# A change to a kernel

A Trainium2 kernel in raw Bass. Each change is traced through the code before it is run; then its result is given, and at the end why.

## The inputs

The reference program's inputs, by name, type and shape:

~~~text
x: float32 [32, 32, 512]
ctx_1024: float32 [32, 257, 512]
mask_1x1xSxS2_ik0: int32 [1, 1, 32, 257]
L0_xattn_Wq: float32 [512, 512]
L0_xattn_bq: float32 [512]
L0_xattn_Wk: float32 [512, 512]
L0_xattn_bk: float32 [512]
L0_xattn_Wv: float32 [512, 512]
L0_xattn_bv: float32 [512]
L0_xattn_Wo: float32 [512, 512]
L0_xattn_bo: float32 [512]
L0_attn_Wq: float32 [512, 512]
L0_attn_bq: float32 [512]
L0_attn_Wk: float32 [512, 512]
L0_attn_bk: float32 [512]
L0_attn_Wv: float32 [512, 512]
L0_attn_bv: float32 [512]
L0_ffn_W1: float32 [8, 512, 2048]
L0_ffn_W2: float32 [8, 2048, 512]
L0_ffn_Wg: float32 [512, 8]
L0_ffn_bg: float32 [8]
~~~

## The kernel

This version passes the check below. Parts that the changes do not touch are left out, as marked.

~~~python
from contextlib import ExitStack
from itertools import count
import concourse.bass as bass
from concourse import mybir
F32 = mybir.dt.float32
F16 = mybir.dt.float16
I32 = mybir.dt.int32
U32 = mybir.dt.uint32
ALU = mybir.AluOpType
ACT = mybir.ActivationFunctionType
AX_X = mybir.AxisListType.X
P = 128
B, S, D = 32, 32, 512
# ... lines 14 to 16 left out
KC = D // P
HC = P // DK
T = B * S
NT = T // P
# ... lines 21 to 24 left out
HALF_SUM_STEPS = {2: 0, 5: 1, 8: 2}
LAST_ROWS = 4 * PB * (D // P)
LM = 256
# ... lines 28 to 33 stand in the diff
CAPS = (160, 160, 160, 160, 136, 112, 136, 120)
STATIC = 2
RANK_AT = (0, 1, 2, 3, 4, 7, 5, 6)
PARTS = [2 if cap > P else 1 for cap in CAPS]
LEAN = PARTS.count(1)
ROUNDS = 1 - (min(CAPS) - T) // CAP
PIECES = 8
NF = D // 2
HT = NT // 2
EPS = 1e-5
SX = 2.0 ** 8
SW = 2.0 ** 12
# ... lines 46 to 49 left out
SF = 2.0 ** 8
SG = 2.0 ** 6
# ... lines 52 to 55 left out
def perceiver_block(nc, i, out):
    ctx = ExitStack()
    with ctx:
# ... lines 59 to 62 left out
        banks = [ctx.enter_context(nc.psum_tensor(f"bank{n}", [P, 512], F32)) for n in range(8)]
        BA, BB, BC, BD, BE, BF, BG, BH = banks
        PROJ_BANKS = (BA, BB, BE)
        SCORE_BANKS = (BC, BD, BF, BH)
# ... lines 67 to 92 left out
            def take(self, shape, dt, parts=P):
                v = view(self.at, shape, dt, parts)
                self.at += -(-size(shape, dt) // 32) * 32
                assert self.at <= self.end, (self.at, self.end)
                return v
        keep = Region(0, 28 * KB)
        x_tok = keep.take([NT, D], F32)
# ... lines 100 to 106 left out
        var_eps = keep.take([NT], F32)
        minus_half = keep.take([NT], F32)
        shift = keep.take([NT], F32)
        rstd = keep.take([NT], F32)
        score_sums = keep.take([PAIRS], F32)
        sums_scaled = keep.take([PAIRS], F32)
        recip = keep.take([PAIRS], F32)
        bk_scaled = keep.take([KC], F32)
# ... lines 115 to 121 stand in the diff
        slot_iota = keep.take([CAP], F32)
        tri16 = keep.take([P], F16)
        ones16 = keep.take([P], F16)
        wg_stage = keep.take([KC, E], F32)
        wg_hl = [keep.take([KC, E], F16) for _ in range(2)]
        bg_bc = keep.take([E], F32)
# ... lines 128 to 132 left out
        logits, is_max, score, slot_of = (keep.take([NT, E], F32) for _ in range(4))
# ... lines 134 to 139 left out
        counts, expert_rank, sorted_counts, order_f = (keep.take([E], F32) for _ in range(4))
        order = keep.take([E], I32)
        place, pair_table = (keep.take([E, E], F32) for _ in range(2))
        ids_table = keep.take([E, 2, E], F32)
        ids_sum = keep.take([E, 2], F32)
        ids_by_expert = [keep.take([E, 2], F32), keep.take([E, 2], F32, parts=CB), keep.take([E, 2], F32)]
        token_cap = keep.take([NT], F32)
        more_rounds = keep.take([1], I32)
# ... lines 148 to 156 stand in the diff
        wk_off = xa.at
        wk = [xa.take([KC, D], F16) for _ in range(2)]
        wv = [xa.take([KC, D], F16) for _ in range(2)]
        wo_off = xa.at
        wo = [xa.take([KC, D], F16) for _ in range(2)]
        attT = [xa.take([KC, T], F16) for _ in range(2)]
        lnT = attT
        stage_off = xa.at
        ctx_stage = [xa.take([KC, PB * LM], F32) for _ in range(2)]
# ... lines 166 to 220 left out
        spec = [[fa.take([KC, D], F32) for _ in range(2)] for _ in range(3)]
# ... lines 222 to 248 left out
        l2_f = xhat1
        l2_hl = [[view(wk_off + (half * 2 + n) * 4 * KB, [HT, D], F16) for n in range(2)] for half in range(2)]
        def l2_tile(n, t):
            return l2_hl[t // HT][n][:, t % HT]
# ... lines 253 to 262 left out
        vlast_stored vl_landed last_zero last_f32 last_f16 p_last_ready pt_landed0 pt_landed1
        fill_ready first_hi first_lo bv_hi bv_lo bk_done ln_var ln_rstd ln_out tr_ps tr_hi tr_free w_hi w_lo bq_done q_ps q_f32 q_hi q_lo ctxl_split last_ps last_hi last_lo
        x_biased proj_ps proj_hi proj_free split_hi split_lo s_ps s_free exp_done
# ... lines 266 to 272 stand in the diff
        def proj_bank(n):
            return PROJ_BANKS[n % 3]
        pv_rows = BG[:].rearrange("p (c b h q) -> p c b h q", b=PB, c=KC, h=2)
# ... lines 276 to 282 left out
        def ln1T_tile(n, t):
            return ln1T[t // HT][n][:, :, t % HT * P:(t % HT + 1) * P]
# ... lines 285 to 288 left out
        def _(sp):
# ... lines 290 to 293 left out
            sp.dma_start(x_tok[:, 0:2], i["x_t"][:, 0:2]).then_inc(s["x_landed0"], 16)
            sp.dma_start(x_tok[:, 2:HT], i["x_t"][:, 2:HT]).then_inc(s["x_landed1"], 16)
# ... lines 296 to 303 left out
            sp.dma_start(x_tok[:, HT:NT], i["x_t"][:, HT:NT]).then_inc(s["x_landed2"], 16)
            sp.dma_start(ctxl_stage, i["ctx_last"]).then_inc(s["ctxl_landed"], 16)
            sp.dma_start(ab_stage, i["ab"]).then_inc(s["ab_landed"], 16)
# ... lines 307 to 335 left out
            for m in range(STEPS):
# ... lines 337 to 339 left out
                if m == 1:
# ... lines 341 to 343 left out
                    for src, dst in ((i["slot_iota"], slot_iota), (i["tri16"], tri16), (i["ones16"], ones16),
# ... lines 345 to 348 left out
                        sp.dma_start(dst, src).then_inc(s["gate_landed"], 16)
# ... lines 350 to 368 left out
            for k in range(PIECES - 1):
                sp.wait_ge(s["e_lo"], from_zero(k - 3))
# ... lines 371 to 383 stand in the diff
                if k == 4:
                    sp.wait_ge(s["l2_stored"], 64)
                    sp.wait_ge(s["xs_done"], 2)
                load_piece(1, 1, k)
            def expert_pieces(n, at):
                e = sp.value_load(order[0:1, bass.ds(at, 1)], min_val=0, max_val=E - 1)
                for k in range(PIECES):
                    sp.wait_ge(s["e_lo"], n * PIECES + (k - 7))
                    load_piece(n, e, k)
            sp.wait_ge(s["routed"], 1)
# ... lines 394 to 402 left out
        def _(pool):
            g = nc.gpsimd
            def power(n):
                ts = slice(LN_GROUPS[n][0], LN_GROUPS[n][-1] + 1)
                pool.wait_ge(s["ln_var"], n + 1)
                g.tensor_tensor(rstd[:, ts], var_eps[:, ts], minus_half[:, ts], ALU.pow).then_inc(s["ln_rstd"], 1)
# ... lines 409 to 424 left out
            def last_keys(m, b):
# ... lines 426 to 428 left out
                g.tensor_tensor(p_last_f[:, js], sm[:, js, LM], recip[:, js], ALU.mult).then_inc(s["last_f32"], 1)
# ... lines 430 to 511 left out
            def l2_lo(t):
                pool.wait_ge(s["l2_hi"], t + 1)
                g.tensor_tensor(l2_tile(1, t), l2_f[:, t, :], l2_tile(0, t), ALU.subtract).then_inc(s["l2_lo"], 1)
            for n in range(2, 5):
                power(n)
            pool.wait_ge(s["unbound"], 4)
            for t in LN_GROUPS[4]:
# ... lines 519 to 526 stand in the diff
            def scatter(n, e):
                for part in range(parts_of(n)):
                    if part == 0 and parts_of(n) == 2:
# ... lines 530 to 538 left out
            def gather_tokens(n, e):
                for part in range(parts_of(n)):
                    g.indirect_dma_start(out=x_rows[part], out_offset=None, in_=i["l2_dram"],
                                         in_offset=bass.IndirectOffsetOnAxis(ap=ids[part][:, e, 0:1].bitcast(U32), axis=0)
                                         ).then_inc(s["x_rows_landed"], 16)
            def expert(n, e):
                if e + 1 < E:
                    if is_first(n - e) and e + 1 == STATIC:
                        pool.wait_ge(s["ids_sorted"], 9)
                        pool.sem_inc(s["pool_waits"], 1)
                    pool.wait_ge(s["xt_ps"], n)
# ... lines 550 to 553 left out
                else:
                    pool.wait_ge(s["x2_stored"], 16)
# ... lines 556 to 559 left out
            def round_(r, first=False):
                if first:
                    pool.wait_ge(s["ids_done"], 1)
                else:
                    pool.wait_ge(s["ids_sorted"], r * 9 + 9)
# ... lines 565 to 570 left out
            pool.wait_ge(s["l2_stored"], 64)
            round_(0, True)
            pool.wait_ge(s["routed"], 1)
# ... lines 574 to 579 left out
        def _(act):
            a = nc.scalar
            def hi(dst, src, scale):
                return a.activation(dst, src, ACT.Copy, scale=scale)
# ... lines 584 to 602 left out
            def query(n):
# ... lines 604 to 606 left out
                a.activation(q_f[n % 2], Q_BANKS[n][:], ACT.Identity, bias=bq_scaled[:, c:c + 1],
                             scale=1.0 / SW).then_inc(s["q_f32"], 1)
            def exp(m, b):
                act.wait_ge(s["s_free"], m * PAIRS + KC + b * KC)
                for j in range(b * KC, b * KC + KC):
                    a.activation(sm[:, j, :], sm[:, j, :], ACT.Exp, bias=neg_max[:, j:j + 1],
                                 scale=-1.0, accum_out=score_sums[:, j:j + 1]
# ... lines 614 to 679 left out
            def step(st, par, landed, cur=True, nxt=True, mixing=None):
# ... lines 681 to 689 left out
                def v_hi(t):
                    if cur:
                        act.wait_ge(s["proj_ps"], n0 + 5 + t)
                        hi(v_hl[0][:, t, :], proj_bank(KC + t)[:], SX / SK).then_inc(s["proj_hi"], 1)
                    else:
                        fold_hi(8 + t)
                def attention_hi():
                    act.wait_ge(s["pv_ps"], st * 2)
                    hi(att_st[0], pv_rows, 1.0 / SP_).then_inc(s["pv_hi"], 1)
# ... lines 699 to 704 left out
                if nxt:
                    act.wait_ge(s[f"ctx_landed{1 - par}"], landed)
                    hi(ctx_hl[1 - par][0], ctx_stage[1 - par], SC).then_inc(s["split_hi"], 1)
# ... lines 708 to 711 left out
                if st - 2 in OUT_STEPS:
                    n = OUT_STEPS.index(st - 2)
                    act.wait_ge(s[f"wo_landed{n}"], 16)
                    hi(wo[0][:, 2 * n:2 * n + 2], wo_stage, SW).then_inc(s["w_hi"], 1)
# ... lines 716 to 730 left out
                    attention_hi()
            for st in range(1, STEPS - 1):
                step(st, st % 2, (st + 1) // 2 * 16 + 16 * (st % 2 == 0), mixing=mixing_of(st))
# ... lines 734 to 740 stand in the diff
                hi(w_hl[k][0], e_stage[at], SG if k < 4 else S2).then_inc(s["e_hi"], 1)
# ... lines 742 to 751 stand in the diff
                a.activation(l2T[:, t].rearrange("p h c x -> p (h c x)"), (BG, BH)[t % 2][:].bitcast(F16), ACT.Copy
                             ).then_inc(s["lt_done"], 1)
            for n, (m, c, half) in enumerate(SPEC_ORDER):
                if n == 6:
                    tokens_hi(ln1T_tile, NT, 1)
                act.wait_ge(s["spec_ps"], n + 1)
                a.activation(spec[m][half][:, c, :], (BC, BD)[n % 2][:], ACT.Identity,
                             bias=dft_bias[:, c, m:m + 1], scale=1.0 / (SX * SF)).then_inc(s["spec_done"], 1)
                if n in EARLY_PIECES:
                    piece_hi(0, EARLY_PIECES.index(n))
                if n == 18:
                    act.wait_ge(s["gate_landed"], 16 * 10)
                    hi(wg_hl[0], wg_stage, SG).then_inc(s["wg_split"], 1)
# ... lines 765 to 787 stand in the diff
                    act.wait_ge(s["h_ps"], n * 8 + k + 1)
                    act.wait_ge(s["h_lo"], from_zero(n * 8 + k - 3))
                    a.activation(hid_f[k % 4][:, :, slots],
                                 H_BANKS[k % 4][:, 0:2 * CAP].rearrange("p (c x) -> p c x", c=2)[:, :, slots],
                                 ACT.Gelu_apprx_tanh, scale=1.0 / (SX * SG)).then_inc(s["gelu_done"], 1)
                    act.wait_ge(s["gelu_done"], n * 8 + k + 1)
                    hi(hid_hl[0][:, 2 * k:2 * k + 2, slots], hid_f[k % 4][:, :, slots], SH).then_inc(s["h_hi"], 1)
# ... lines 795 to 817 left out
            act.wait_ge(s["routed"], 1)
# ... lines 819 to 825 left out
        def _(dve):
            v = nc.vector
            chain = count(1)
            def lo(dst, src, scale, h):
                return v.scalar_tensor_tensor(dst, src, scale, h, ALU.mult, ALU.subtract)
            def variances(ts, scale=1.0):
                for t in ts:
                    last = v.bn_aggr(mean_var[:, t, :], stats[:, t, :])
                last.then_inc(s["chain_dve"], 1)
                dve.wait_ge(s["chain_dve"], next(chain))
                v.tensor_scalar(var_eps[:, ts[0]:ts[-1] + 1], mean_var[:, ts[0]:ts[-1] + 1, 1], EPS, scale, ALU.add,
                                ALU.mult).then_inc(s["ln_var"], 1)
            def normalise(n, dst):
                dve.wait_ge(s["ln_rstd"], n + 1)
                for t in LN_GROUPS[n]:
                    v.tensor_scalar(dst[:, t, :], x_tok[:, t, :], mean_var[:, t, 0:1], rstd[:, t:t + 1],
                                    ALU.subtract, ALU.mult).then_inc(s["ln_out"], 1)
# ... lines 843 to 871 left out
            def scores(st, j):
                bank = SCORE_BANKS[j % 4]
# ... lines 874 to 980 left out
            def step(st, par, cur=True, nxt=True, mixing=None):
# ... lines 982 to 1012 left out
                if st - 2 in OUT_STEPS:
                    n = OUT_STEPS.index(st - 2)
                    dve.wait_ge(s["w_hi"], 3 + n)
                    lo(wo[1][:, 2 * n:2 * n + 2], wo_stage, SW, wo[0][:, 2 * n:2 * n + 2]).then_inc(s["w_lo"], 1)
# ... lines 1017 to 1045 left out
            def x1(t):
                dve.wait_ge(s["wo_ps"], t + 1)
                v.scalar_tensor_tensor(x_tok[:, t, :], (BE, BF, BA, BB)[t % 4][:], 1.0 / (SX * SW), x_tok[:, t, :],
                                       ALU.mult, ALU.add).then_inc(s["x1_done"], 1)
# ... lines 1050 to 1054 left out
            last.then_inc(s["chain_dve"], 1)
            dve.wait_ge(s["chain_dve"], next(chain))
            variances(LN_GROUPS[2])
            x1(HT)
            normalise(2, xhat1)
            x1(HT + 1)
            x1(HT + 2)
            tokens_lo(ln1T_tile, NT, range(HT))
            last = x1(HT + 3)
            last.then_inc(s["chain_dve"], 1)
# ... lines 1065 to 1070 stand in the diff
            rr, ii, ri, ir = (bind_sums[:, n] for n in range(4))
            a1, a2, b2 = (lhs_bind[:, n] for n in range(3))
            def bind(half, parity):
                bs = slice(half * (B // 2), (half + 1) * (B // 2))
                k_, v_ = (spec[m][half][:, 2 * parity:2 * parity + 2] for m in (1, 2))
                by_batch = prod.rearrange("p r (b q) -> p r b q", q=S)
                done = BIND_PRODUCTS[half][parity]
                dve.wait_ge(s["spec_done"], BIND_SPECTRA[half][parity])
                v.tensor_tensor(prod, k_, v_, ALU.mult).then_inc(s["products"], 1)
                dve.wait_ge(s["products"], done + 1)
                v.reduce_sum(bind_sums[:, 0:2, parity, bs], by_batch, AX_X).then_inc(s["products"], 1)
                dve.wait_ge(s["products"], done + 2)
                v.tensor_tensor(prod[:, 0], k_[:, 0], v_[:, 1], ALU.mult)
                v.tensor_tensor(prod[:, 1], k_[:, 1], v_[:, 0], ALU.mult).then_inc(s["products"], 1)
                dve.wait_ge(s["products"], done + 3)
                v.reduce_sum(bind_sums[:, 2:4, parity, bs], by_batch, AX_X).then_inc(s["products"], 1)
# ... lines 1087 to 1091 left out
                if parity == 0:
                    last.then_inc(s["chain_dve"], 1)
                    dve.wait_ge(s["chain_dve"], next(chain))
# ... lines 1095 to 1098 left out
                last.then_inc(s["chain_dve"], 1)
                dve.wait_ge(s["chain_dve"], next(chain))
            def unbind(half, parity):
# ... lines 1102 to 1107 left out
                dve.wait_ge(s["spec_done"], UNBIND_SPECTRA[half][parity])
# ... lines 1109 to 1112 left out
                for r in range(2):
                    dve.wait_ge(s["products"], UNBIND_PRODUCTS[half][parity] + 1 + r)
                    last = v.tensor_tensor(part(1, r), part(1, r), prod[:, r].rearrange("p (b q) -> p b q", q=S), ALU.add)
                last.then_inc(s["unbound"], 1)
                dve.wait_ge(s["unbound"], n + 1)
            def halves(t):
                return x_tok[:, t, :].rearrange("p (h n) -> p h n", h=2)
            def add_even(t):
                even = (BA, BB, BE, BF)[t % 4][:, 0:NF]
                return v.tensor_tensor(halves(t), halves(t), even.unsqueeze(1).broadcast_to((P, 2, NF)), ALU.add)
            def x2(t):
                both, odd = halves(t), (BA, BB, BE, BF)[t % 4][:, NF:D]
                dve.wait_ge(s["irfft_ps"], t + 1)
                if t not in EARLY_EVENS:
                    add_even(t).then_inc(s["chain_dve"], 1)
                    dve.wait_ge(s["chain_dve"], next(chain))
                v.tensor_tensor(both[:, 0], both[:, 0], odd, ALU.add)
# ... lines 1130 to 1138 stand in the diff
            unbind(0, 0)
            piece_lo(0, 1)
            bind(0, 1)
            unbind(0, 1)
            piece_lo(0, 2)
# ... lines 1144 to 1146 left out
            last.then_inc(s["chain_dve"], 1)
            dve.wait_ge(s["chain_dve"], next(chain))
            variances(LN_GROUPS[4], SX ** -2)
            dve.wait_ge(s["wg_split"], 1)
            lo(wg_hl[1], wg_stage, SG, wg_hl[0]).then_inc(s["wg_split"], 1)
            normalise(4, l2_f)
            bind(1, 1)
            unbind(1, 0)
            unbind(1, 1)
# ... lines 1156 to 1164 stand in the diff
                if n == 6:
# ... lines 1166 to 1188 stand in the diff
            v.tensor_tensor(is_max, logits, by_expert(top), ALU.is_equal).then_inc(s["chain_dve"], 1)
            dve.wait_ge(s["chain_dve"], next(chain))
            v.tensor_tensor(score, is_max, by_tile(rank_order), ALU.mult).then_inc(s["chain_dve"], 1)
            dve.wait_ge(s["chain_dve"], next(chain))
            v.reduce_max(top2, score, AX_X).then_inc(s["chain_dve"], 1)
            dve.wait_ge(s["chain_dve"], next(chain))
            v.tensor_tensor(onehot16, score, by_expert(top2), ALU.is_equal).then_inc(s["onehot_done"], 1)
            dve.wait_ge(s["onehot_done"], 1)
            v.tensor_tensor(own_ids, onehot16.unsqueeze(3).broadcast_to((P, NT, E, 2)),
                            tok_ids.unsqueeze(2).broadcast_to((P, NT, E, 2)), ALU.mult).then_inc(s["own_done"], 1)
            dve.wait_ge(s["rank_ps"], 1)
            v.scalar_tensor_tensor(slot_of, BD[:, 0:NT * E].rearrange("p (t e) -> p t e", e=E), 1.0, onehot16,
                                   ALU.add, ALU.mult).then_inc(s["chain_dve"], 1)
            dve.wait_ge(s["chain_dve"], next(chain))
            v.reduce_max(own_rank, slot_of, AX_X).then_inc(s["chain_dve"], 1)
            dve.wait_ge(s["chain_dve"], next(chain))
            def slots(rank):
                for half in range(2):
                    ts = slice(half * HT, (half + 1) * HT)
# ... lines 1208 to 1215 left out
            def gathered(n):
                slots = slice(0, caps_of(n))
                dve.wait_ge(s["xt_ps"], n)
# ... lines 1219 to 1226 left out
            def chained(op):
                op.then_inc(s["chain_dve"], 1)
                dve.wait_ge(s["chain_dve"], next(chain))
# ... lines 1230 to 1241 left out
                v.tensor_scalar(more_rounds, most, 0.0, None, ALU.is_gt).then_inc(s["routed"], 1)
            def sort_ids(r):
                at = STATIC if is_first(r) else 0
                dve.wait_ge(s["ids_taken"], r + 1)
                for n, (table, of) in enumerate(zip((ids[0], ids[1], quarter_ids), ids_by_expert)):
                    parts = CB if n == 1 else P
                    pairs = (parts, E - at, 2, E)
                    v.tensor_tensor(ids_table[0:parts, at:],
                                    of.rearrange("p e n -> p n e").unsqueeze(1).broadcast_to(pairs),
                                    place[0:parts, at:].unsqueeze(2).broadcast_to(pairs), ALU.mult
                                    ).then_inc(s["ids_sorted"], 1)
                    dve.wait_ge(s["ids_sorted"], r * 9 + (3 * n + 1))
                    v.reduce_sum(ids_sum[0:parts, at:], ids_table[0:parts, at:], AX_X).then_inc(s["ids_sorted"], 1)
                    dve.wait_ge(s["ids_sorted"], r * 9 + (3 * n + 2))
                    v.tensor_copy(table[:, at:], ids_sum[0:parts, at:]).then_inc(s["ids_sorted"], 1)
                    if n < 2:
                        dve.wait_ge(s["ids_sorted"], r * 9 + (3 * n + 3))
            def take_ids(r):
                dve.wait_ge(s["ids_ps"], r + 1)
# ... lines 1261 to 1271 left out
                numbers(ids_by_expert, E).then_inc(s["ids_taken"], 1)
# ... lines 1273 to 1285 left out
            def expert(n, prev=True, nxt=True, first=False):
                slots = slice(0, caps_of(n))
                if prev:
                    rows_out(n - 1)
                for k in range(FC // 2):
                    dve.wait_ge(s["h_hi"], n * 8 + k + 1)
                    v.scalar_tensor_tensor(hid_hl[1][:, 2 * k:2 * k + 2, slots], hid_f[k % 4][:, :, slots], SH,
                                           hid_hl[0][:, 2 * k:2 * k + 2, slots], ALU.mult, ALU.subtract
# ... lines 1294 to 1311 stand in the diff
                    for k in range(4, PIECES - 2):
                        piece_lo(n + 1, k)
            def round_(r, first):
                if first:
                    slots(slot_of[:, :, 0])
# ... lines 1317 to 1327 stand in the diff
                    sort_ids(r)
                    for k in range(PIECES - 2):
                        piece_lo(r * E, k)
                    gathered(r * E)
                expert(r * E, prev=False, first=first)
                if first:
# ... lines 1334 to 1341 left out
            dve.wait_ge(s["routed"], 1)
            with dve.If(dve.value_load(more_rounds[0:1, 0:1], min_val=0, max_val=1) > 0):
# ... lines 1344 to 1348 left out
                with dve.Fori(1, ROUNDS) as r:
                    v.tensor_scalar(own_rank, own_rank, -float(CAP), None, ALU.add).then_inc(s["ranks_moved"], 1)
# ... lines 1351 to 1354 left out
        def _(pe):
            m = nc.tensor
            def product(out_ap, pairs):
                pairs = list(pairs)
                for n, (w, x) in enumerate(pairs):
                    last = m.matmul(out_ap, w, x, start=(n == 0), stop=(n == len(pairs) - 1))
                return last
            def split_product(out_ap, w, x, wi, xi):
                return product(out_ap, [(u[wi(c)], z[xi(c)]) for c in range(KC) for u, z in hl_passes(w, x)])
            def transpose_tokens(base, src, half):
                for t in range(half * HT, (half + 1) * HT):
                    pe.wait_ge(s["ln_out"], base + t + 1)
# ... lines 1367 to 1544 left out
            step(STEPS, cur=False)
            def bias_spectra():
                pe.wait_ge(s["ab_split"], 3)
# ... lines 1548 to 1554 stand in the diff
            for t in range(NT):
                pe.wait_ge(s["att_copied"], (2 * t + 2) * (2 * HC))
                pe.wait_ge(s["x1_done"], from_zero(t - 3))
# ... lines 1558 to 1560 left out
                split_product((BE, BF, BA, BB)[t % 4][:], attT, wo,
                              lambda k: (slice(None), k, slice(t * P, (t + 1) * P)),
                              lambda k: (slice(None), k, slice(None))).then_inc(s["wo_ps"], 1)
                if t == NT - 2:
                    pe.wait_ge(s["abias_done"], 1)
# ... lines 1566 to 1569 left out
            def spectra(ns):
                for n in ns:
                    mm, c, half = SPEC_ORDER[n]
                    pe.wait_ge(s["spec_done"], from_zero(n - 1))
                    split_product((BC, BD)[n % 2][:], wf[mm], ln1T[half],
                                  lambda k: (slice(None), k, slice(c * P, (c + 1) * P)),
                                  lambda k: (slice(None), k, slice(None))).then_inc(s["spec_ps"], 1)
            def back(t, parity):
                pe.wait_ge(s["x2_done"], from_zero(t - 3))
                pe.wait_ge(s["unbound"], 2 * (t // HT) + parity + 1)
# ... lines 1580 to 1582 left out
            def gate_transpose(t):
                pe.wait_ge(s["l2_lo"], t + 1)
                pe.wait_ge(s["lt_done"], from_zero(t - 1))
                bank = (BG, BH)[t % 2][:].bitcast(F16)
                for n in range(2):
                    for c in range(KC):
                        slot = n * KC + c
                        last = m.transpose(bank[:, slot * P:(slot + 1) * P], l2_tile(n, t)[:, c * P:(c + 1) * P], ident16)
                last.then_inc(s["lt_ps"], 1)
            def gate(t):
                pe.wait_ge(s["lt_done"], t + 1)
                return product(BC[:, t * E:(t + 1) * E],
                               [(l2T[:, t, u, c, :], wg_hl[z][:, c, :]) for c in range(KC)
                                for u, z in ((0, 0), (0, 1), (1, 0))])
# ... lines 1597 to 1601 left out
            pe.wait_ge(s["idft_landed"], 16)
            for t in range(HT):
                for parity in range(2):
# ... lines 1605 to 1628 stand in the diff
                for _ in range(times):
                    m.matmul(BF[:].rearrange("p (c x) -> p c x", c=KC), ones16,
                             ones16.unsqueeze(1).broadcast_to((P, KC, P)), start=True, stop=True)
            keep_clock(WAIT_FILLERS[0])
            pe.wait_ge(s["onehot_done"], 1)
            m.matmul(BD[:, 0:NT * E], tri16, onehot16.rearrange("p t e -> p (t e)"), start=True, stop=False)
            for k in range(NT - 1):
                last = m.matmul(BD[:, (k + 1) * E:NT * E].rearrange("p (t e) -> p t e", e=E), ones16,
                                onehot16[:, k:k + 1, :].broadcast_to((P, NT - 1 - k, E)), start=False, stop=(k == NT - 2))
            last.then_inc(s["rank_ps"], 1)
            product(BE[:, 0:E], [(ones16, onehot16[:, k, :]) for k in range(NT)]).then_inc(s["count_ps"], 1)
            def first_gather():
                keep_clock(WAIT_FILLERS[1])
                def gather(c, z, ts):
                    for t in ts:
                        last = m.matmul(FIRST_BANKS[c][:, z * CAP:(z + 1) * CAP], l2_tile(z, t)[:, c * P:(c + 1) * P],
                                        perm[:, t, :], start=(t == 0), stop=(t == NT - 1))
# ... lines 1646 to 1653 stand in the diff
                pe.wait_ge(s["own_done"], 1)
                pe.wait_ge(s["perm_done"], 2 * r + 4)
                product(BH[:, 0:2 * E], [(perm[:, t, 0:P], own_ids[:, t].rearrange("p e n -> p (e n)"))
                                         for t in range(NT)])
                for j in range(KC):
                    last = product(BH[j * CB:(j + 1) * CB, 2 * E:4 * E],
                                   [(perm[:, t, P:CAP], own_ids[:, t].rearrange("p e n -> p (e n)")) for t in range(NT)])
                last.then_inc(s["ids_ps"], 1)
            def token_transposes(n):
                pe.wait_ge(s["x_rows_landed"], rows_before(n + 1) - 16 * PARTS[0])
                for part, (lo_, hi_) in enumerate(((0, P), (P, CAP))[:parts_of(n)]):
                    for z in range(2):
                        bank = (BG, BH)[z][:].bitcast(F16)
# ... lines 1667 to 1670 left out
                last.then_inc(s["xt_ps"], 1)
# ... lines 1672 to 1742 left out
WAIT_FILLERS = (4, 5)
OUT_STEPS = (10, 12)
FILLERS = 11
LN_GROUPS = [range(HT), range(HT, NT)] * 2 + [range(HT), range(HT, HT + 2), range(HT + 2, NT)]
def host_constants():
# ... lines 1748 to 1758 left out
    hi = fs.astype(np.float16)
    dft16 = np.stack([hi, (fs - hi).astype(np.float16)])
    def chunks(a):
        return np.ascontiguousarray(a.reshape(KC, P, -1).swapaxes(0, 1))
    e, g = np.arange(P)[:, None], np.arange(h)[None, :]
    even, odd = 2 * np.pi * ((2 * e * np.arange(h + 1)) % D) / D, 2 * np.pi * ((e * (2 * g + 1)) % D) / D
    half = np.stack([np.concatenate([np.cos(even), -np.sin(even[:, 1:h])], 1),
                     np.concatenate([np.cos(odd), -np.sin(odd)], 1)], 1)
# ... lines 1767 to 1791 left out
def lay_out(x, ctx_1024, mask_1x1xSxS2_ik0, L0_xattn_Wq, L0_xattn_bq, L0_xattn_Wk, L0_xattn_bk, L0_xattn_Wv,
# ... lines 1793 to 1796 left out
    def chunks(w):
        return np.ascontiguousarray(a(w).reshape(KC, P, -1).swapaxes(0, 1))
# ... lines 1799 to 1806 left out
    last = c[:, LM].reshape(B, KC, P).transpose(2, 1, 0)
    zero = np.zeros_like(a(L0_attn_bq))
    return {
        "x_t": np.ascontiguousarray(a(x).reshape(NT, P, D).swapaxes(0, 1)),
        "ctx_t": np.ascontiguousarray(main), "ctx_last": np.ascontiguousarray(last),
        "mask": np.ascontiguousarray(a(mask_1x1xSxS2_ik0).reshape(S, L)),
        "wq_t": chunks(a(L0_xattn_Wq).T), "wk_t": chunks(a(L0_xattn_Wk).T), "wv_t": chunks(a(L0_xattn_Wv).T),
        "wo_t": chunks(a(L0_xattn_Wo).T),
        "bq": column(L0_xattn_bq), "bk": column(L0_xattn_bk), "bv": a(L0_xattn_bv).reshape(1, KC, P), "bo": a(L0_xattn_bo),
        "awt": np.stack([mirrored(a(w).T) for w in (L0_attn_Wq, L0_attn_Wk, L0_attn_Wv)]),
# ... lines 1817 to 1823 stand in the diff
    import concourse.bacc as bacc
    from concourse.bass_utils import run_bass_kernel_spmd
# ... lines 1826 to 1830 left out
    i["l2_dram"] = nc.dram_tensor("l2_dram", (T, 2 * D), F16, kind="Internal").ap()
    i["x2_dram"] = nc.dram_tensor("x2_dram", (T, D), F32, kind="Internal").ap()
# ... lines 1833 to 1836 left out
~~~

## The check

Each version is built for the chip and then run in the instruction-level simulator with its race detector on. The run must end, and the outputs must be finite and agree with the reference within bounds. A version can fail by a data race, a semaphore race, a deadlock, NaN or inf, wrong values, a read of memory that it has not written, or a refusal by the build. The simulator fills memory that was never written with NaN and refuses most reads of bytes that still belong to an earlier tile.

## Change 1, to the kernel above

~~~diff
--- before.py
+++ after.py
@@ -28,6 +28,7 @@
 PAIRS = PB * KC
 P_BLOCKS = 2 * KC * LM // P + 1
 E, FF = 8, 2048
+AB = 4 + E
 FC = FF // P
 CAP = 160
 CB = CAP - P
@@ -115,7 +116,9 @@
         neg_max = keep.take([PAIRS], F32)
         diag = keep.take([PAIRS], F32, parts=LAST_ROWS)
         own_head = keep.take([2], F32)
-        dft_bias = keep.take([KC, 4], F32)
+        dft_bias = keep.take([KC, AB], F32)
+        gate_spectra = dft_bias[:, :, 4:AB]
+        std1 = keep.take([HT], F32)
         lhs_bind = keep.take([3, 2, B], F32)
         bind_sums = keep.take([4, 2, B], F32)
         perm = keep.take([NT, CAP], F16)
@@ -148,9 +151,9 @@
         ids = [keep.take([E, 2], I32), keep.take([E, 2], I32, parts=CB)]
         quarter_ids = keep.take([E, 2], I32)
         quarter_offset = keep.take([2], F32)
-        ab_stage = keep.take([2, 2, 4], F32)
-        ab_sd = keep.take([2, 2, 4], F32)
-        ab = [keep.take([2, 2, 4], F16) for _ in range(2)]
+        ab_stage, ab_sd = (z.rearrange("p t e -> p (t e)")[:, 0:4 * AB].rearrange("p (a k m) -> p a k m", a=2, k=2)
+                           for z in (is_max, score))
+        ab = [keep.take([2, 2, AB], F16) for _ in range(2)]
         xa = Region(28 * KB, 204 * KB)
         q_off = xa.at
         qT = [xa.take([KC, T], F16) for _ in range(2)]
@@ -266,7 +269,7 @@
         sums_sc recip_done p_hi p_lo q_ready vl_ready pe_waits pv_ps pv_hi pv_free att_copied
         wo_ps x1_done fold_ps fold_hi fold_free wt_sums wt_halves wt_rows ab_split abias_ps abias_done wt_hi wt_lo spec_ps spec_done
         products unbound even_ps even_added irfft_ps x2_done chain_dve chain_pool pool_waits
-        gate_landed l2_shift l2_normal x2_stored l2_stored x_rows_landed own_done xt_ps ids_taken ids_sorted ids_ps wg_split l2_hi l2_lo lt_ps lt_done logits_ps onehot_done rank_ps count_ps routed
+        gate_landed l2_shift l2_normal x2_stored l2_stored x_rows_landed own_done xt_ps ids_taken ids_sorted ids_ps wg_split gate_spectra_ready gate_tokens_ps l2_hi l2_lo lt_ps lt_done logits_ps onehot_done rank_ps count_ps routed
         e_landed0 e_landed1 e_landed2 e_landed3 e_landed4 e_landed5 e_landed6 e_landed7 e_hi e_lo perm_done first_ps xs_done h_ps gelu_done h_hi h_lo
         y_ps y_main y_head y_out ids_done rows_landed scattered ranks_moved""".split()
         s = {n: sem(n) for n in names}
@@ -371,13 +374,14 @@
                 load_piece(0, 0, k)
             l2_rows = i["l2_dram"].rearrange("(h t p) (n d) -> h n p t d", h=2, p=P, n=2)
             for half in range(2):
+                if half:
+                    sp.wait_ge(s["x2_done"], NT)
+                    sp.dma_start(i["x2_dram"].rearrange("(t p) d -> p t d", p=P), x_tok).then_inc(s["x2_stored"], 16)
                 sp.wait_ge(s["l2_lo"], half * HT + HT)
                 for n in range(2):
                     sp.dma_start(l2_rows[half, n], l2_hl[half][n]).then_inc(s["l2_stored"], 16)
             sp.wait_ge(s["e_lo"], PIECES - 4)
             load_piece(0, 0, PIECES - 1)
-            sp.wait_ge(s["x2_done"], NT)
-            sp.dma_start(i["x2_dram"].rearrange("(t p) d -> p t d", p=P), x_tok).then_inc(s["x2_stored"], 16)
             for k in range(PIECES):
                 if k < 4:
                     sp.wait_ge(s["e_lo"], k + 5)
@@ -519,8 +523,8 @@
                 l2_lo(t)
             power(5)
             power(6)
-            l2_lo(LN_GROUPS[5][0])
-            l2_lo(LN_GROUPS[5][1])
+            for t in range(HT, NT):
+                l2_lo(t)
             out_rows = (out.rearrange("b q d -> (b q) d"), out.rearrange("b q (j d) -> (b q j) d", d=P))
             x2_dram_rows = (i["x2_dram"], i["x2_dram"].rearrange("t (j d) -> (t j) d", d=P))
             row_ids, row_counts = (ids[0], quarter_ids), (T, T * KC)
@@ -734,7 +738,7 @@
             step(STEPS - 1, 1, 0, nxt=False)
             step(STEPS, 0, 0, cur=False, nxt=False)
             act.wait_ge(s["abias_ps"], 1)
-            hi(dft_bias, BG[:, 0:KC * 4].rearrange("p (c m) -> p c m", c=KC), 1.0 / (SW * SW)).then_inc(s["abias_done"], 1)
+            hi(dft_bias, BG[:, 0:KC * AB].rearrange("p (c m) -> p c m", c=KC), 1.0 / (SW * SW)).then_inc(s["abias_done"], 1)
             def piece_hi(n, k):
                 at = piece_stage(n, k)
                 act.wait_ge(s[f"e_landed{at}"], piece_landed(n, k))
@@ -742,10 +746,10 @@
             tokens_hi(ln1T_tile, NT, 0)
             act.wait_ge(s["abias_done"], 1)
             def l2_split(t):
-                if t in LN_GROUPS[5]:
+                if t < HT:
+                    act.wait_ge(s["ln_out"], 2 * NT + t + 1)
+                else:
                     act.wait_ge(s["l2_normal"], t - HT + 1)
-                else:
-                    act.wait_ge(s["ln_out"], 2 * NT + (t + 1 if t < HT else t - 1))
                 hi(l2_tile(0, t), l2_f[:, t, :], 1.0).then_inc(s["l2_hi"], 1)
             def gate_transpose_out(t):
                 act.wait_ge(s["lt_ps"], t + 1)
@@ -765,23 +769,18 @@
                 if n == 20:
                     for t in range(HT):
                         l2_split(t)
+            for k in range(4, PIECES - 2):
+                piece_hi(0, k)
             act.wait_ge(s["unbound"], 2)
             for t in range(HT):
                 gate_transpose_out(t)
-            act.wait_ge(s["l2_shift"], 1)
-            for t in LN_GROUPS[5]:
-                a.activation(l2_f[:, t, :], x_tok[:, t, :], ACT.Identity, bias=shift[:, t:t + 1],
-                             scale=rstd[:, t:t + 1]).then_inc(s["l2_normal"], 1)
-                l2_split(t)
-            act.wait_ge(s["unbound"], 4)
-            gate_transpose_out(HT)
-            l2_split(HT + 2)
-            gate_transpose_out(HT + 1)
-            l2_split(HT + 3)
-            gate_transpose_out(HT + 2)
-            gate_transpose_out(HT + 3)
-            for k in range(4, PIECES - 2):
-                piece_hi(0, k)
+            act.wait_ge(s["gate_tokens_ps"], 1)
+            for n, ts in enumerate(LN_GROUPS[5:]):
+                act.wait_ge(s["l2_shift"], n + 1)
+                for t in ts:
+                    a.activation(l2_f[:, t, :], x_tok[:, t, :], ACT.Identity, bias=shift[:, t:t + 1],
+                                 scale=rstd[:, t:t + 1]).then_inc(s["l2_normal"], 1)
+                    l2_split(t)
             def expert(n, prev=True, nxt=True):
                 slots = slice(0, caps_of(n))
                 for k in range(FC // 2):
@@ -1065,6 +1064,12 @@
             dve.wait_ge(s["chain_dve"], next(chain))
             variances(LN_GROUPS[3])
             normalise(3, xhat1)
+            v.scalar_tensor_tensor(std1, var_eps[:, HT:NT], 1.0 / (SX * SG), rstd[:, HT:NT], ALU.mult, ALU.mult)
+            dve.wait_ge(s["abias_done"], 1)
+            v.memset(gate_spectra[0:1, 0], 0.0)
+            v.tensor_scalar(gate_spectra[0:1, 1], gate_spectra[0:1, 1], 0.5, None, ALU.mult
+                            ).then_inc(s["gate_spectra_ready"], 1)
+            dve.wait_ge(s["gate_spectra_ready"], 1)
             def piece_lo(n, k):
                 dve.wait_ge(s["e_hi"], n * 8 + k + 1)
                 lo(w_hl[k][1], e_stage[piece_stage(n, k)], SG if k < 4 else S2, w_hl[k][0]).then_inc(s["e_lo"], 1)
@@ -1130,9 +1135,6 @@
                 v.tensor_tensor(both[:, 1], both[:, 1], odd, ALU.subtract).then_inc(s["x2_done"], 1)
                 dve.wait_ge(s["x2_done"], t + 1)
                 return v.bn_stats(stats[:, t, :], x_tok[:, t, :])
-            def l2_lo(t):
-                dve.wait_ge(s["l2_hi"], t + 1)
-                v.tensor_tensor(l2_tile(1, t), l2_f[:, t, :], l2_tile(0, t), ALU.subtract).then_inc(s["l2_lo"], 1)
             piece_lo(0, 0)
             bind(0, 0)
             tokens_lo(ln1T_tile, NT, range(HT, NT))
@@ -1156,9 +1158,9 @@
             for n, t in enumerate(EARLY_EVENS):
                 dve.wait_ge(s["even_ps"], t - HT + 1)
                 add_even(t).then_inc(s["even_added"], 1)
-            def first_shift():
-                dve.wait_ge(s["ln_rstd"], 6)
-                ts = slice(LN_GROUPS[5][0], LN_GROUPS[5][-1] + 1)
+            def shift_of(n):
+                dve.wait_ge(s["ln_rstd"], n + 1)
+                ts = slice(LN_GROUPS[n][0], LN_GROUPS[n][-1] + 1)
                 v.scalar_tensor_tensor(shift[:, ts], mean_var[:, ts, 0], -1.0, rstd[:, ts],
                                        ALU.mult, ALU.mult).then_inc(s["l2_shift"], 1)
             for n, (t, u) in ((5, LN_GROUPS[5]), (6, LN_GROUPS[6])):
@@ -1166,23 +1168,33 @@
                     dve.wait_ge(s["even_added"], len(EARLY_EVENS))
                 x2(t)
                 if n == 6:
-                    first_shift()
+                    shift_of(5)
                 x2(u).then_inc(s["chain_dve"], 1)
                 dve.wait_ge(s["chain_dve"], next(chain))
                 variances((t, u), SX ** -2)
-            normalise(6, l2_f)
-            dve.wait_ge(s["l2_lo"], HT + 2)
-            for t in LN_GROUPS[6]:
-                l2_lo(t)
-            piece_lo(0, 3)
             def by_tile(z):
                 return z.unsqueeze(1).broadcast_to((P, NT, E))
             def by_expert(z):
                 return z.unsqueeze(2).broadcast_to((P, NT, E))
+            def half_by_expert(z):
+                return z.unsqueeze(2).broadcast_to((P, HT, E))
+            halves_ps = BC[:, 0:4 * HT * E].rearrange("p (n t e) -> p n t e", n=4, e=E)
+            late = logits[:, HT:NT]
             dve.wait_ge(s["logits_ps"], 1)
-            v.scalar_tensor_tensor(
-                logits, BC[:, 0:NT * E].rearrange("p (t e) -> p t e", e=E), 1.0 / (SX * SG), by_tile(bg_bc),
-                ALU.mult, ALU.add).then_inc(s["chain_dve"], 1)
+            v.scalar_tensor_tensor(logits[:, 0:HT], halves_ps[:, 0], 1.0 / (SX * SG),
+                                   bg_bc.unsqueeze(1).broadcast_to((P, HT, E)), ALU.mult, ALU.add)
+            v.tensor_tensor(late, halves_ps[:, 2], half_by_expert(std1), ALU.mult).then_inc(s["chain_dve"], 1)
+            dve.wait_ge(s["chain_dve"], next(chain))
+            for n in (1, 3):
+                v.scalar_tensor_tensor(late, halves_ps[:, n], 2.0 / D, late, ALU.mult, ALU.add
+                                       ).then_inc(s["chain_dve"], 1)
+                dve.wait_ge(s["chain_dve"], next(chain))
+            dve.wait_ge(s["ln_rstd"], 7)
+            v.scalar_tensor_tensor(late, late, 1.0 / SX, half_by_expert(rstd[:, HT:NT]), ALU.mult, ALU.mult
+                                   ).then_inc(s["chain_dve"], 1)
+            shift_of(6)
+            dve.wait_ge(s["chain_dve"], next(chain))
+            v.tensor_tensor(late, late, bg_bc.unsqueeze(1).broadcast_to((P, HT, E)), ALU.add).then_inc(s["chain_dve"], 1)
             dve.wait_ge(s["chain_dve"], next(chain))
             v.reduce_max(top, logits, AX_X).then_inc(s["chain_dve"], 1)
             dve.wait_ge(s["chain_dve"], next(chain))
@@ -1294,18 +1306,21 @@
                                            ).then_inc(s["h_lo"], 1)
                     if first and k == 2:
                         take_ids(0)
-                    if first and k == 4:
+                    if first and k == 5:
                         expert_order()
-                    if first and k == 6:
+                    if first and k == 7:
                         sort_ids(0)
-                    if k == 0:
+                    if first:
+                        if k in (0, 2, 4):
+                            piece_lo(0, 5 + k // 2)
+                    elif k == 0:
                         piece_lo(n, PIECES - 2)
                     elif k == 2:
                         piece_lo(n, PIECES - 1)
                     elif nxt and k == 3:
                         piece_lo(n + 1, 0)
                 if nxt:
-                    for k in range(1, 4):
+                    for k in range(0 if first else 1, 4):
                         piece_lo(n + 1, k)
                 if nxt:
                     gathered(n + 1)
@@ -1317,11 +1332,11 @@
                     dve.wait_ge(s["count_ps"], 1)
                     v.tensor_copy(counts, BE[:, 0:E]).then_inc(s["chain_dve"], 1)
                     dve.wait_ge(s["chain_dve"], next(chain))
-                    piece_lo(0, 4)
+                    piece_lo(0, 3)
                     for c in range(KC):
                         first_gathered(c)
                     slots(own_rank)
-                    piece_lo(0, 5)
+                    piece_lo(0, 4)
                 else:
                     slots(own_rank)
                     take_ids(r)
@@ -1548,7 +1563,7 @@
                 pe.wait_ge(s["pv_free"], STEPS * PB)
                 for c in range(KC):
                     parity, part = divmod(c, 2)
-                    last = product(BG[:, c * 4:(c + 1) * 4],
+                    last = product(BG[:, c * AB:(c + 1) * AB],
                                    [(z[:, parity, k, part * P:(part + 1) * P], u[:, parity, k, :]) for k in range(2)
                                     for u, z in hl_passes(ab, dft)])
                 last.then_inc(s["abias_ps"], 1)
@@ -1605,24 +1620,40 @@
                     last = back(t, parity)
                 last.then_inc(s["irfft_ps"], 1)
             spectra(range(16, 24))
+            def gate_tokens(t):
+                at = (NT + t - HT) * E
+                return product(BC[:, at:at + E],
+                               [(ln1T_tile(u, t)[:, c, :], wg_hl[z][:, c, :]) for c in range(KC)
+                                for u, z in ((0, 0), (0, 1), (1, 0))])
+            def gate_spectrum(t, parity):
+                pe.wait_ge(s["unbound"], 2 + parity + 1)
+                at = (t + 2 * parity * HT) * E
+                return product(BC[:, at:at + E],
+                               [(spec[1][1][:, c, (t - HT) * P:(t - HT + 1) * P], gate_spectra[:, c, :])
+                                for c in (2 * parity, 2 * parity + 1)])
             for t in range(HT, NT):
                 back(t, 0).then_inc(s["even_ps"], 1)
+            pe.wait_ge(s["gate_spectra_ready"], 1)
+            pe.wait_ge(s["spec_done"], 24)
+            for t in range(HT, HT + 2):
+                gate_spectrum(t, 0)
             for t in range(HT, NT):
                 if t in EARLY_EVENS:
                     pe.wait_ge(s["even_added"], EARLY_EVENS.index(t) + 1)
                 back(t, 1).then_inc(s["irfft_ps"], 1)
+                if t in (HT + 1, HT + 2):
+                    gate_transpose(t - HT - 1)
+            pe.wait_ge(s["wg_split"], 2)
+            for t in range(HT, NT):
+                last = gate_tokens(t)
+            last.then_inc(s["gate_tokens_ps"], 1)
+            gate_transpose(2)
+            for t in range(HT + 2, NT):
+                gate_spectrum(t, 0)
+            gate_transpose(3)
+            for t in range(HT, NT):
+                gate_spectrum(t, 1)
             for t in range(HT):
-                gate_transpose(t)
-            pe.wait_ge(s["wg_split"], 2)
-            pe.wait_ge(s["spec_done"], 24)
-            for t in range(HT):
-                gate(t)
-            gate_transpose(HT)
-            gate_transpose(HT + 1)
-            gate_transpose(HT + 2)
-            gate(HT)
-            gate_transpose(HT + 3)
-            for t in range(HT + 1, NT):
                 last = gate(t)
             last.then_inc(s["logits_ps"], 1)
             def keep_clock(times):
@@ -1646,8 +1677,10 @@
                     return last
                 for half in range(2):
                     pe.wait_ge(s["perm_done"], 1 + half)
+                    pe.wait_ge(s["l2_hi"], HT + half * HT)
                     for c in range(KC):
                         gather(c, 0, range(half * HT, (half + 1) * HT))
+                pe.wait_ge(s["l2_lo"], NT)
                 for c in range(KC):
                     gather(c, 1, range(NT)).then_inc(s["first_ps"], 1)
             def slot_ids(r):
@@ -1817,7 +1850,8 @@
         "wg": chunks(L0_ffn_Wg), "bg": a(L0_ffn_bg),
         "w1": np.ascontiguousarray(a(L0_ffn_W1).reshape(E, KC, P, 4, 512).transpose(0, 3, 2, 1, 4)).reshape(E * 4, P, -1),
         "w2": np.ascontiguousarray(a(L0_ffn_W2).reshape(E, KC, KC, P, D).transpose(0, 1, 3, 2, 4)).reshape(E * 4, P, -1),
-        "ab": chunks(np.stack([a(L0_attn_bq), a(L0_attn_bk), a(L0_attn_bv), zero], 1)).reshape(P, 2, 2, 4),
+        "ab": chunks(np.stack([a(L0_attn_bq), a(L0_attn_bk), a(L0_attn_bv), zero,
+                                 *a(L0_ffn_Wg).T], 1)).reshape(P, 2, 2, AB),
     }
 def kernel(**inputs):
     import numpy as np
~~~

### Trace

1. The hunks in order.
 - `AB = 4 + E` = 12.
 - `dft_bias` becomes [KC, AB]; new `gate_spectra` view and `std1`; `ab_stage`/`ab_sd` become views of `is_max`/`score`; `ab` widens.
 - Semaphores `gate_spectra_ready` and `gate_tokens_ps` are added.
 - SP: the x2 store moves ahead of the second l2 half.
 - Pool: `l2_lo` for all t in 4..7.
 - ACT: wider bias copy; `l2_split` condition; pieces 4 and 5 move before the transposes; late l2 all on ACT.
 - DVE: `std1` and gate spectra; `l2_lo` and `normalise(6)` removed; `shift_of`; logits assembled from four parts of BC; `piece_lo` rescheduled.
 - PE: wider abias product in BG; `gate_tokens`, `gate_spectrum`; only four gate transposes; new waits in `first_gather`.
 - Host: `ab` carries the gate's weights.

2. Space and aliases. `dft_bias` grows 64 to 192 B, `std1` adds 32, each `ab` goes 32 to 96 B, and two 64 B stages leave: +160 B in `keep`. The region's total cannot be formed because some takes are left out. `is_max` holds 64 floats and the view needs 48. Both names are taken before the alias. DVE writes `is_max` and `score` only after `logits_ps`, far after `ab_split`, which PE waited for in `bias_spectra`. No overlap in time.

3. Host and bias product. `chunks(Wg)` gives P x KC x E, so Wg is [D, E] and `Wg.T` gives eight rows of length D. The stack is [512, 12], and reshapes to (P,2,2,12). BG columns c*12..c*12+11 total 48. The copy reads the same 48 columns. Consistent.

4. Are the gate spectra initialised and ordered? ACT writes all of `dft_bias`, incrementing `abias_done`; DVE waits for it, zeroes row 0 of c=0, halves row 0 of c=1. The host layout has cos columns 0..h, then sines, so with h=128 these rows are DC and Nyquist. Zeroed DC is the mean that the layer norm subtracts; 0.5 with the later 2/D is right for Nyquist. ACT's spectra read columns 0..2 as bias, disjoint from 4..11. PE waits for `gate_spectra_ready`. The memset has no increment, but its successor on the same queue writes other bytes (c=1), and the increment comes after both on one strictly FIFO engine; DVE then waits itself. Closed.

5. `std1`. It reads `var_eps` and `rstd` for tiles 4..7 after `normalise(3)` waited `ln_rstd` 4, so Pool's power is done, and Pool's wait on `ln_var` covers the variance. Variance times its -1/2 power is the standard deviation, times 1/(SX*SG). Pool's `power(5)` overwrites `rstd` only after `ln_var` 6, later on DVE. Closed.

6. BC layout. With E=8, HT=4, NT=8: `gate(t)` columns 0..31, `gate_spectrum(t,0)` at t*8 = 32..63, `gate_tokens` at (8+t-4)*8 = 64..95, `gate_spectrum(t,1)` at (t+8)*8 = 96..127. `halves_ps` is [4,4,8] over 128 columns; DVE uses n=0 early, n=2 times std1, n=1 and n=3 with 2/D. Matches. Each group finishes before the next `start`, so the cleared bits of the bank harm no open sum. The Trainium skill's PSUM page says `first_mm` clears bits and not data, so finished groups stay.

7. Is BC free? The last spectrum there is n=22; PE waits `spec_done` 24. DVE reads only after `logits_ps`, on PE's last gate. Each DVE instruction takes one PSUM input. Closed.

8. Are the moving data right for `gate_spectrum`? `unbind` adds into `part(1, r)`, and the wait is `unbound` 3 or 4, as `back` has for half 1. Token slice (t-4)*128 in `spec[1][1]`, both fp32. The scale inside `back` is left out, so 2/D rests on the inverse transform being the ordinary one. Nothing printed contradicts it.

9. Algebra. `late` = std*(xhat1·Wg) + spectral dot, times rstd2/SX; `variances(..., SX**-2)` makes rstd2 = SX/std2, so the factor cancels. Both x1's mean and the DC are removed with the second mean. Then `bg_bc`. In-place chains have waits between them.

10. Deadlock around PE and ACT? `gate_transpose(0)` sits after `back(5,1)`: needs `l2_lo` 1, from Pool after `unbound` 4, with `l2_hi` from ACT at n==20. (1): `l2_lo` 2. (2): `lt_done` 1; (3): `lt_done` 2. ACT does pieces 4, 5, then transposes out; piece 4 load needs `e_lo` 1, piece 5 needs 2, and DVE delivers `piece_lo(0,0)`, `(0,1)` after spectra that ACT has already finished. Then `gate_tokens_ps`, which PE raises before transpose 2. No cycle. `shift_of(5)` waits Pool's `power(5)`, behind l2_lo(0..3), already satisfiable. `shift_of(6)` follows `logits_ps`, which needs `lt_done` 4 and no late l2.

11. Late l2. ACT waits `l2_shift` 1, then 2; DVE's `ln_rstd` waits cover `rstd`. `l2_normal` reaches 1..4 and each split waits t-3. `l2_hi` reaches 8, Pool's `l2_lo` 8. `ln_out` now ends at 2*NT+4, and the split for t<4 asks at most that. PE gathers wait `l2_hi` 4 then 8, then `l2_lo` 8, replacing cover formerly given by the late transposes. SP's stores still total 64 on `l2_stored`.

12. Expert pieces. `e_lo` sequence: 0,1,2 early; 3 and 4 in `round_`; 5,6,7 at k=0,2,4; then (1,0..3). SP needs 4 for piece 7, then 5..8 for (1,0..3). ACT's order in `expert` is partly left out; DVE at k=0,2,4 asks `e_hi` 6, 7, 8, of which 6 is already raised. Piece 7 is loaded once `e_lo` is 4, before the expert. Each piece occurs once. PE's waits for these pieces are left out.

13. Earlier writes by `piece_hi(0,4)` and `(0,5)`: do `w_hl[4]` and `[5]` lie on bytes `bind`, `back` or `gate_tokens` still read? Their addresses are in the omitted allocation lines, as are `l2T` and `ln1T`. ACT has `spec_ps` 24 by then, so projection weights of the spectra are finished, but other aliases cannot be excluded. No printed line shows an overlap.

14. Extended lifetime of `l2_f`: first-expert inputs come from `first_ps`, which follows PE's `l2_lo` wait; SP's piece 7 load follows `l2_lo` 8 too. Closed.

15. Weighing. No printed fault. The riskiest access is the extended read of `ln1T` and `spec` under earlier `piece_hi` writes, open only in unseen addresses; the late l2 reads close at `pe.wait_ge(s["l2_lo"], NT)`. The remaining doubts are the unseen aliases and the unseen total of `keep`. The forecast is a pass, and if it fails, most likely a race.

Verdict before the run: it passes the check (chance of passing: 71 in 100).

### Result

The version failed with a data race.

~~~text
PsumBankConflict: PSUM bank conflict (core 0): PE WRITE(bank5) and the earlier DVE READ(bank5) both use PSUM bank 5, partitions 0-31, and nothing orders them: the earlier instruction is DVE instruction #874 and engine PE is only synchronized with DVE instructions through #857.
Prior Instruction I-4563 : DVE TensorTensor out=[dt.float32@arena_set+3840:[[52224, 128], [1, 256]]] in=[dt.float32@arena_set+3840:[[52224, 128], [1, 256]], dt.float32@bank5_set+256:[[512, 128], [1, 256]]] op=AluOpType.subtract  update:S[x2_done]++1
Current Instruction I-7317 :  PE Matmult out=[dt.float32@bank5_set:[[512, 128], [1, 512]]] in=[dt.float16@arena_set+12176:[[104448, 128], [0, 4], [1, 128]], dt.float16@arena_set+12176:[[104448, 128], [1, 128]]] start_tensor_calc=True stop_tensor_calc=True tile_size=(128, 128) tile_position=(0, 0) 
~~~

## Trying a fix

The message sets PE's `ones16` matmul over all of bank 5, `BF`, against DVE #874, a subtract that reads `BF` from column 256 and raises `x2_done`. PE is synchronized with DVE only through #857. Destination offset 3840 is 7*512+256, so the reader is `x2(7)`. The writer is the first matmul of `keep_clock(WAIT_FILLERS[0])`, which precedes the `onehot_done` wait. Before the change, `gate_transpose(7)` waited for `l2_lo` 8, raised by DVE after `x2(7)`. The change removed the four late transposes, and its `gate(t)` loop needs only `lt_done` 4; `back(7, 1)` asks only `x2_done` 4. A repair can order the fillers after that last read. A wait for `x2_done` 8 there does so without delaying the gate products. The later rank, count and gather matmuls already follow DVE results.

~~~diff
--- before.py
+++ after.py
@@ -1661,4 +1661,5 @@
                     m.matmul(BF[:].rearrange("p (c x) -> p c x", c=KC), ones16,
                              ones16.unsqueeze(1).broadcast_to((P, KC, P)), start=True, stop=True)
+            pe.wait_ge(s["x2_done"], NT)
             keep_clock(WAIT_FILLERS[0])
             pe.wait_ge(s["onehot_done"], 1)
~~~

The eighth `x2_done` comes from the very subtract named, and DVE raises them in order, so every odd and even read of the back banks is then finished. No cycle arises: `x2(7)` needs `irfft_ps` 8, and `shift_of(5)` needs Pool's `power(5)`, both available without the fillers, and `logits_ps` is already raised. No count or space changes. The remaining risk is a second fault in the rescheduled expert pieces or unseen aliases, which this early stop may have hidden. Chance of passing: 77 in 100.

The patched version passed the check.

The run confirms that `pe.wait_ge(s["x2_done"], NT)` clears the reported conflict and that nothing else in the check fails; the patched version was not run on a chip. The wait cures the fault and asks for no later count than the eighth. The same wait at the head of `keep_clock` would also serve.

## Why change 1 failed

A PE write and a DVE read of one PSUM bank in the same 32-partition quadrant need an order between them: the rule comes from the message and the Trainium skill's PSUM page. Before the change, the late gate transposes gave it through their wait on DVE's `l2_lo`. By that page a chip could be harmed: an overlap raises `PSUM_COLLISION`, and a filler landing first would replace the data. Not run on a chip.

The trace in hindsight. No step visited `keep_clock`, although its body and the call right after `last.then_inc(s["logits_ps"], 1)` are printed. Step 11 came closest: it noted new waits "replacing cover formerly given by the late transposes", but credited that cover only to the gathers' reads of the late l2 tiles. Step 7 asked only whether BC was free, and step 10 looked for cycles, not for lost order.

Listing what PE issues between the last `back` and `onehot_done` would have met `m.matmul(BF[:]...`, and the bank tuple in `x2` shows who else uses that bank.

Step 15's fallback guess, a race, was the right class, but it placed the risk in unseen aliases of `ln1T` and `spec`. The two clashing accesses are both printed. Step 15's "No printed fault" was therefore false, and the unseen aliases and the total of `keep` were not the only remaining doubts. The recounted sums, including the 160 B of step 2 and the BC columns of step 6, hold. The patched version passed with the aliases and the total of `keep` as the change left them.

To carry over. When a change removes instructions whose semaphore wait ordered later work, walk the same queue onward to every unguarded write, clock fillers included, and for each PSUM bank that such a write shares with another engine, on the same partition quadrants, find a remaining wait that covers its last reader.
